# Deeper flight of row gathers in the attention stream: three indirect DMAs in the air over four landing semaphores per ring slot

A Trainium2 kernel in raw Bass, reviewed for correctness before it was run.

## The reference

~~~python
import numpy as np
import jax
import jax.numpy as jnp
def _softmax(x, axis=-1):
    return jax.nn.softmax(x, axis=axis)
def _gelu(x):
    return jax.nn.gelu(x, approximate=True)
def _silu(x):
    return jax.nn.silu(x)
def _sigmoid(x):
    return jax.nn.sigmoid(x)
def _layernorm(x, axis=-1, eps=1e-05):
    m = jnp.mean(x, axis=axis, keepdims=True)
    v = jnp.var(x, axis=axis, keepdims=True)
    return (x - m) / jnp.sqrt(v + eps)
def _scatter_add(tgt, idx, src, axis=0):
    return tgt.at[idx].add(src)
def _segment_sum(src, seg, n):
    return jax.ops.segment_sum(src, seg, n)
kernel_name = 'mk_gnn_preln_d4_gnn_r32_31e075'
def setup_inputs(seed: int=0):
    np.random.seed(seed)
    _w = jnp.asarray
    def _rec_inputs():
        import jax
        import jax.numpy as jnp
        _gk = jax.random.key(seed)
        x = -0.0003713 + 1 * jax.random.normal(jax.random.fold_in(_gk, 1), (3125, 128), jnp.float32)
        src = jax.random.randint(jax.random.fold_in(_gk, 2), (50000,), 0, 3125, jnp.int32)
        dst = jax.random.randint(jax.random.fold_in(_gk, 3), (50000,), 0, 3125, jnp.int32)
        _o = jnp.argsort(dst, stable=True)
        src = src[_o]
        dst = dst[_o]
        return (x, src, dst)
    x, src, dst = _rec_inputs()
    def _L0_gnn_setup():
        import jax, jax.numpy as jnp
        import numpy as np
        NUM_NODES = 3125
        NUM_EDGES = 50000
        D = 128
        key = jax.random.key(seed)
        k1, k2, k3, k4 = jax.random.split(key, 4)
        x = jax.random.normal(k1, (NUM_NODES, D), dtype=jnp.float32)
        W_lin = jax.random.normal(k2, (D, D), dtype=jnp.float32) * (1.0 / np.sqrt(D))
        W_agg = jax.random.normal(k3, (D, D), dtype=jnp.float32) * (1.0 / np.sqrt(D))
        edge_index = jax.random.randint(k4, (2, NUM_EDGES), 0, NUM_NODES, dtype=jnp.int64)
        return {'x': x, 'W_lin': W_lin, 'W_agg': W_agg, 'edge_index': edge_index}
    _L0_gnn_all = _L0_gnn_setup()
    _L0_gnn_in = {k: v for k, v in _L0_gnn_all.items() if k in ('W_lin', 'W_agg')}
    del _L0_gnn_all
    def _L1_gnn_setup():
        import jax, jax.numpy as jnp
        import numpy as np
        N, E = (50000, 18750)
        IN, H, M, OUT = (128, 256, 256, 128)
        def _sage(x, src, dst, W_l, b_l, W_r, n):
            agg = jax.ops.segment_sum(x[src], dst, num_segments=n)
            deg = jax.ops.segment_sum(jnp.ones((src.shape[0],), x.dtype), dst, num_segments=n)
            agg = agg / jnp.maximum(deg, 1.0)[:, None]
            return agg @ W_l.T + b_l + x @ W_r.T
        key = jax.random.key(seed)
        ks = jax.random.split(key, 20)
        def lin(k, o, i):
            s = 1.0 / np.sqrt(i)
            return jax.random.normal(k, (o, i), jnp.float32) * s
        inp = {'x': jax.random.normal(ks[0], (N, IN), jnp.float32), 'edge_index': jax.random.randint(ks[1], (2, E), 0, N, jnp.int64), 'W_l1': lin(ks[2], H, IN), 'b_l1': jnp.zeros((H,), jnp.float32), 'W_r1': lin(ks[3], H, IN), 'W_l2': lin(ks[4], H, H), 'b_l2': jnp.zeros((H,), jnp.float32), 'W_r2': lin(ks[5], H, H), 'res1_W': lin(ks[6], H, IN), 'res1_b': jnp.zeros((H,), jnp.float32), 'res2_W': lin(ks[7], H, IN), 'res2_b': jnp.zeros((H,), jnp.float32), 'fc1_W': lin(ks[8], M, H), 'fc1_b': jnp.zeros((M,), jnp.float32), 'fc2_W': lin(ks[9], M, M), 'fc2_b': jnp.zeros((M,), jnp.float32), 'fc3_W': lin(ks[10], OUT, M), 'fc3_b': jnp.zeros((OUT,), jnp.float32)}
        return inp
    _L1_gnn_all = _L1_gnn_setup()
    _L1_gnn_in = {k: v for k, v in _L1_gnn_all.items() if k in ('W_l1', 'b_l1', 'W_r1', 'W_l2', 'b_l2', 'W_r2', 'res1_W', 'res1_b', 'res2_W', 'res2_b', 'fc1_W', 'fc1_b', 'fc2_W', 'fc2_b', 'fc3_W', 'fc3_b')}
    del _L1_gnn_all
    def _L2_gnn_setup():
        import jax, jax.numpy as jnp
        import numpy as np
        N = 10000
        E = 20000
        D_IN = 128
        D_OUT = 128
        key = jax.random.key(seed)
        k1, k2, k3, k4, k5, k6, k7 = jax.random.split(key, 7)
        x = jax.random.normal(k1, (N, D_IN), dtype=jnp.float32)
        edge_index = jax.random.randint(k2, (2, E), 0, N, dtype=jnp.int64)
        s = 1.0 / np.sqrt(D_IN)
        W_self = jax.random.uniform(k3, (D_OUT, D_IN), minval=-s, maxval=s, dtype=jnp.float32)
        b_self = jax.random.uniform(k4, (D_OUT,), minval=-s, maxval=s, dtype=jnp.float32)
        W_nei = jax.random.uniform(k5, (D_OUT, D_IN), minval=-s, maxval=s, dtype=jnp.float32)
        b_nei = jax.random.uniform(k6, (D_OUT,), minval=-s, maxval=s, dtype=jnp.float32)
        return {'x': x, 'edge_index': edge_index, 'W_self': W_self, 'b_self': b_self, 'W_nei': W_nei, 'b_nei': b_nei}
    _L2_gnn_all = _L2_gnn_setup()
    _L2_gnn_in = {k: v for k, v in _L2_gnn_all.items() if k in ('W_self', 'b_self', 'W_nei', 'b_nei')}
    del _L2_gnn_all
    def _L3_gnn_setup():
        import jax, jax.numpy as jnp
        import numpy as np
        N = 3125
        E = 50000
        IN_DIM = 128
        OUT_DIM = 128
        H = 4
        HD = OUT_DIM // H
        NEG_SLOPE = 0.2
        EPS_SOFTMAX = 1e-08
        EPS_LN = 1e-05
        def _attention_aggregate(h_proj, sender, receiver, attn_vec, num_nodes):
            h_sender = h_proj[sender]
            h_receiver = h_proj[receiver]
            e = jnp.einsum('ehd,hd->eh', h_sender, attn_vec[:, :HD]) + jnp.einsum('ehd,hd->eh', h_receiver, attn_vec[:, HD:])
            e = jax.nn.leaky_relu(e, NEG_SLOPE)
            e_max = jax.ops.segment_max(e, receiver, num_segments=num_nodes)
            alpha = jnp.exp(e - e_max[receiver])
            alpha_sum = jax.ops.segment_sum(alpha, receiver, num_segments=num_nodes)
            alpha = alpha / (alpha_sum[receiver] + EPS_SOFTMAX)
            msg = h_sender * alpha[..., None]
            return jax.ops.segment_sum(msg, receiver, num_segments=num_nodes)
        key = jax.random.key(seed)
        ks = jax.random.split(key, 6)
        h = jax.random.normal(ks[0], (N, IN_DIM), dtype=jnp.float32)
        edge_index = jax.random.randint(ks[1], (2, E), 0, N, dtype=jnp.int32)
        W = jax.random.normal(ks[2], (IN_DIM, OUT_DIM), dtype=jnp.float32) / np.sqrt(IN_DIM)
        W_self = jax.random.normal(ks[3], (IN_DIM, OUT_DIM), dtype=jnp.float32) / np.sqrt(IN_DIM)
        a_in = jax.random.normal(ks[4], (H, 2 * HD), dtype=jnp.float32) * 0.01
        a_out = jax.random.normal(ks[5], (H, 2 * HD), dtype=jnp.float32) * 0.01
        bias = jnp.zeros((OUT_DIM,), dtype=jnp.float32)
        ln_gamma = jnp.ones((OUT_DIM,), dtype=jnp.float32)
        ln_beta = jnp.zeros((OUT_DIM,), dtype=jnp.float32)
        return {'h': h, 'edge_index': edge_index, 'W': W, 'W_self': W_self, 'a_in': a_in, 'a_out': a_out, 'bias': bias, 'ln_gamma': ln_gamma, 'ln_beta': ln_beta}
    _L3_gnn_all = _L3_gnn_setup()
    _L3_gnn_in = {k: v for k, v in _L3_gnn_all.items() if k in ('W', 'W_self', 'a_in', 'a_out', 'bias', 'ln_gamma', 'ln_beta')}
    del _L3_gnn_all
    return {'x': x, 'src': src, 'dst': dst, 'L0_gnn_W_lin': _L0_gnn_in['W_lin'], 'L0_gnn_W_agg': _L0_gnn_in['W_agg'], 'L1_gnn_W_l1': _L1_gnn_in['W_l1'], 'L1_gnn_b_l1': _L1_gnn_in['b_l1'], 'L1_gnn_W_r1': _L1_gnn_in['W_r1'], 'L1_gnn_W_l2': _L1_gnn_in['W_l2'], 'L1_gnn_b_l2': _L1_gnn_in['b_l2'], 'L1_gnn_W_r2': _L1_gnn_in['W_r2'], 'L1_gnn_res1_W': _L1_gnn_in['res1_W'], 'L1_gnn_res1_b': _L1_gnn_in['res1_b'], 'L1_gnn_res2_W': _L1_gnn_in['res2_W'], 'L1_gnn_res2_b': _L1_gnn_in['res2_b'], 'L1_gnn_fc1_W': _L1_gnn_in['fc1_W'], 'L1_gnn_fc1_b': _L1_gnn_in['fc1_b'], 'L1_gnn_fc2_W': _L1_gnn_in['fc2_W'], 'L1_gnn_fc2_b': _L1_gnn_in['fc2_b'], 'L1_gnn_fc3_W': _L1_gnn_in['fc3_W'], 'L1_gnn_fc3_b': _L1_gnn_in['fc3_b'], 'L2_gnn_W_self': _L2_gnn_in['W_self'], 'L2_gnn_b_self': _L2_gnn_in['b_self'], 'L2_gnn_W_nei': _L2_gnn_in['W_nei'], 'L2_gnn_b_nei': _L2_gnn_in['b_nei'], 'L3_gnn_W': _L3_gnn_in['W'], 'L3_gnn_W_self': _L3_gnn_in['W_self'], 'L3_gnn_a_in': _L3_gnn_in['a_in'], 'L3_gnn_a_out': _L3_gnn_in['a_out'], 'L3_gnn_bias': _L3_gnn_in['bias'], 'L3_gnn_ln_gamma': _L3_gnn_in['ln_gamma'], 'L3_gnn_ln_beta': _L3_gnn_in['ln_beta']}
def reference(x, src, dst, L0_gnn_W_lin, L0_gnn_W_agg, L1_gnn_W_l1, L1_gnn_b_l1, L1_gnn_W_r1, L1_gnn_W_l2, L1_gnn_b_l2, L1_gnn_W_r2, L1_gnn_res1_W, L1_gnn_res1_b, L1_gnn_res2_W, L1_gnn_res2_b, L1_gnn_fc1_W, L1_gnn_fc1_b, L1_gnn_fc2_W, L1_gnn_fc2_b, L1_gnn_fc3_W, L1_gnn_fc3_b, L2_gnn_W_self, L2_gnn_b_self, L2_gnn_W_nei, L2_gnn_b_nei, L3_gnn_W, L3_gnn_W_self, L3_gnn_a_in, L3_gnn_a_out, L3_gnn_bias, L3_gnn_ln_gamma, L3_gnn_ln_beta):
    import jax
    import jax.numpy as jnp
    def _L0_gnn_ref(x, W_lin, W_agg, edge_index):
        import jax, jax.numpy as jnp
        import numpy as np
        NUM_NODES = 3125
        NUM_EDGES = 50000
        D = 128
        row, col = (edge_index[0], edge_index[1])
        num_nodes = x.shape[0]
        msgs = x[row]
        summed = jax.ops.segment_sum(msgs, col, num_segments=num_nodes)
        count = jax.ops.segment_sum(jnp.ones((row.shape[0],), x.dtype), col, num_segments=num_nodes)[:, None]
        agg = summed / jnp.maximum(count, 1.0)
        out = agg @ W_agg.T + x @ W_lin.T
        norm = jnp.linalg.norm(out, axis=-1, keepdims=True)
        return out / jnp.maximum(norm, 1e-12)
    def _L1_gnn_ref(x, edge_index, W_l1, b_l1, W_r1, W_l2, b_l2, W_r2, res1_W, res1_b, res2_W, res2_b, fc1_W, fc1_b, fc2_W, fc2_b, fc3_W, fc3_b):
        import jax, jax.numpy as jnp
        import numpy as np
        N, E = (50000, 18750)
        IN, H, M, OUT = (128, 256, 256, 128)
        def _sage(x, src, dst, W_l, b_l, W_r, n):
            agg = jax.ops.segment_sum(x[src], dst, num_segments=n)
            deg = jax.ops.segment_sum(jnp.ones((src.shape[0],), x.dtype), dst, num_segments=n)
            agg = agg / jnp.maximum(deg, 1.0)[:, None]
            return agg @ W_l.T + b_l + x @ W_r.T
        src, dst = (edge_index[0], edge_index[1])
        n = x.shape[0]
        res1 = x @ res1_W.T + res1_b
        res2 = x @ res2_W.T + res2_b
        h = jax.nn.elu(_sage(x, src, dst, W_l1, b_l1, W_r1, n))
        h = jax.nn.elu(_sage(h, src, dst, W_l2, b_l2, W_r2, n)) + res1
        h = jax.nn.elu(h @ fc1_W.T + fc1_b)
        h = jax.nn.elu(h @ fc2_W.T + fc2_b) + res2
        return jax.nn.softplus(h @ fc3_W.T + fc3_b)
    def _L2_gnn_ref(x, edge_index, W_self, b_self, W_nei, b_nei):
        import jax, jax.numpy as jnp
        import numpy as np
        N = 10000
        E = 20000
        D_IN = 128
        D_OUT = 128
        row, col = (edge_index[0], edge_index[1])
        n = x.shape[0]
        m = x[col]
        summed = jax.ops.segment_sum(m, row, num_segments=n)
        cnt = jax.ops.segment_sum(jnp.ones((m.shape[0],), m.dtype), row, num_segments=n)
        nei = summed / (cnt[:, None] + 1e-12)
        h = x @ W_self.T + b_self + nei @ W_nei.T + b_nei
        return jax.nn.relu(h)
    def _L3_gnn_ref(h, edge_index, W, W_self, a_in, a_out, bias, ln_gamma, ln_beta):
        import jax, jax.numpy as jnp
        import numpy as np
        N = 3125
        E = 50000
        IN_DIM = 128
        OUT_DIM = 128
        H = 4
        HD = OUT_DIM // H
        NEG_SLOPE = 0.2
        EPS_SOFTMAX = 1e-08
        EPS_LN = 1e-05
        def _attention_aggregate(h_proj, sender, receiver, attn_vec, num_nodes):
            h_sender = h_proj[sender]
            h_receiver = h_proj[receiver]
            e = jnp.einsum('ehd,hd->eh', h_sender, attn_vec[:, :HD]) + jnp.einsum('ehd,hd->eh', h_receiver, attn_vec[:, HD:])
            e = jax.nn.leaky_relu(e, NEG_SLOPE)
            e_max = jax.ops.segment_max(e, receiver, num_segments=num_nodes)
            alpha = jnp.exp(e - e_max[receiver])
            alpha_sum = jax.ops.segment_sum(alpha, receiver, num_segments=num_nodes)
            alpha = alpha / (alpha_sum[receiver] + EPS_SOFTMAX)
            msg = h_sender * alpha[..., None]
            return jax.ops.segment_sum(msg, receiver, num_segments=num_nodes)
        n = h.shape[0]
        h_proj = (h @ W).reshape(n, H, HD)
        h_self = h @ W_self
        src, dst = (edge_index[0], edge_index[1])
        h_in = _attention_aggregate(h_proj, src, dst, a_in, n)
        h_out = _attention_aggregate(h_proj, dst, src, a_out, n)
        combined = h_self + h_in.reshape(n, -1) + h_out.reshape(n, -1) + bias
        mean = combined.mean(axis=-1, keepdims=True)
        var = combined.var(axis=-1, keepdims=True)
        normed = (combined - mean) * jax.lax.rsqrt(var + EPS_LN)
        return normed * ln_gamma + ln_beta
    edge_index = jnp.stack([src, dst])
    h = jnp.maximum(_layernorm(x, axis=-1), 0.0)
    x = x + _L0_gnn_ref(h, L0_gnn_W_lin, L0_gnn_W_agg, edge_index)
    h = jnp.maximum(_layernorm(x, axis=-1), 0.0)
    x = x + _L1_gnn_ref(h, edge_index, L1_gnn_W_l1, L1_gnn_b_l1, L1_gnn_W_r1, L1_gnn_W_l2, L1_gnn_b_l2, L1_gnn_W_r2, L1_gnn_res1_W, L1_gnn_res1_b, L1_gnn_res2_W, L1_gnn_res2_b, L1_gnn_fc1_W, L1_gnn_fc1_b, L1_gnn_fc2_W, L1_gnn_fc2_b, L1_gnn_fc3_W, L1_gnn_fc3_b)
    h = jnp.maximum(_layernorm(x, axis=-1), 0.0)
    x = x + _L2_gnn_ref(h, edge_index, L2_gnn_W_self, L2_gnn_b_self, L2_gnn_W_nei, L2_gnn_b_nei)
    h = jnp.maximum(_layernorm(x, axis=-1), 0.0)
    x = x + _L3_gnn_ref(h, edge_index, L3_gnn_W, L3_gnn_W_self, L3_gnn_a_in, L3_gnn_a_out, L3_gnn_bias, L3_gnn_ln_gamma, L3_gnn_ln_beta)
    return x
_drawn_inputs = setup_inputs
def setup_inputs(seed=0):
    import zlib
    import numpy as np
    out = dict(_drawn_inputs(seed))
    spreads = {'L1_gnn_b_l1': (0.0, 0.272),
     'L1_gnn_b_l2': (0.0, 0.284),
     'L1_gnn_res1_b': (0.0, 0.1),
     'L1_gnn_res2_b': (0.0, 0.1),
     'L1_gnn_fc1_b': (0.0, 0.304),
     'L1_gnn_fc2_b': (0.0, 0.1),
     'L1_gnn_fc3_b': (0.0, 0.1),
     'L3_gnn_bias': (0.0, 0.1),
     'L3_gnn_ln_gamma': (1.0, 0.2),
     'L3_gnn_ln_beta': (0.0, 0.1)}
    factors = {'L3_gnn_a_in': 30.098, 'L3_gnn_a_out': 31.387}
    for name, (base, spread) in spreads.items():
        noise = np.random.default_rng([zlib.crc32(name.encode()), seed]).standard_normal(out[name].shape)
        drawn = base * np.exp(spread * noise) if base else spread * noise
        out[name] = jnp.asarray(drawn.astype(out[name].dtype))
    for name, factor in factors.items():
        out[name] = (out[name] * factor).astype(out[name].dtype)
    return out
~~~

## The kernel before

This version passed the check below.

Parts that the change does not touch are left out, as marked.

~~~python
from contextlib import ExitStack
import numpy as np
import concourse.bass as bass
from concourse import mybir
F32 = mybir.dt.float32
F16 = mybir.dt.float16
BF16 = mybir.dt.bfloat16
I32 = mybir.dt.int32
ALU = mybir.AluOpType
ACT = mybir.ActivationFunctionType
AX_X = mybir.AxisListType.X
P = 128
N_NODES, N_EDGES, D = 3125, 50000, 128
TILES = -(-N_NODES // P)
NP_ = TILES * P
TAIL = N_NODES - (TILES - 1) * P
EP = 125
EC = N_EDGES // EP
GROUP = 8
SLOTS = 2 * GROUP
LAP = 4
BANDS = 2
BW = NP_ // BANDS
BQ = 4
CELLS = TILES * BANDS
BUCKETS = (TILES, CELLS)
# ... lines 27 to 29 left out
CH = tuple(chunk_bound(b) for b in BUCKETS)
CHUNKS = max(CH)
ST = tuple(c // SLOTS for c in CH)
GR = tuple(c // GROUP for c in CH)
LP = tuple(c // (GROUP * LAP) for c in CH)
SB = (0, ST[0])
GB = (0, GR[0])
CB = (0, CH[0])
LB = (0, LP[0])
AHEAD_OH, AHEAD_T = 3, 2
RING = 3
HALVES = 2 * RING
BLK = 400
NBLK = NP_ // BLK
HEADS, HD = 4, 32
H1 = 256
SC = 4 * HEADS
SPLIT = 3
ROW_ATT = D + SPLIT * HEADS
RING1 = 3
NEG_BIG = -float(2.0 ** 100)
BANK = 512
DEG_COL = NP_
LAST = BUCKETS[0] - 1
C_ID, C_TRI, C_TRII, C_IOTA, C_ONE, C_PID = 0, 128, 256, 384, 384 + CHUNKS, 384 + CHUNKS + 128
C_PICK = C_PID + 1
C_ALL = C_PICK + HEADS * P
BASE = 8
SIGNS = SPLIT * HEADS + 2 * BASE + BASE // 2
_W = [("L0_lin", D), ("L0_agg", D), ("l1", H1), ("r1", H1), ("l2", 2 * H1), ("r2", 2 * H1), ("res1", H1),
      ("res2", H1), ("fc1", 2 * H1), ("fc2", 2 * H1), ("fc3", 2 * D), ("L2_self", D), ("L2_nei", D),
      ("L3_W", D), ("L3_self", D), ("L3_WT", D)]
W_AT = {}
# ... lines 63 to 66 left out
W_ALL = _at
BCOL = {"b_l1": 0, "b_l2": 2, "res1": 4, "res2": 6, "fc1": 8, "fc2": 10}
B_ALL = 12
ROW = {"fc3": 0, "L2_self": 1, "L2_nei": 2, "L3_bias": 3, "gamma": 4, "beta": 5}
ROWS = 6
# ... lines 72 to 78 left out
def gnn_kernel(nc, edges, x_in, consts, steps, weights, bias_cols, bias_rows, attn, out):
    with ExitStack() as ctx:
        def sb(name, shape, dt=F32):
            return ctx.enter_context(nc.sbuf_tensor(name, shape, dt))
        def sem(name):
            return ctx.enter_context(nc.semaphore(name))
        def dram(name, shape, dt=F32):
            return nc.dram_tensor(name, shape, dt, kind="Internal").ap()
        PS = ctx.enter_context(nc.psum_tensor("PS", [P, 8 * BANK], F32))
# ... lines 88 to 96 left out
        W = sb("W", [P, W_ALL])
# ... lines 98 to 123 left out
        ACT_COLS = 3
# ... lines 125 to 159 left out
        RING_D, RING_S, RING_A = 4, 2, 4
        oh_d = [view(7200 + s * BW // 2, BW // 2).bitcast(F16) for s in range(RING_D)]
        oh_s = [view(10400 + s * GROUP * P // 2, GROUP * P // 2).bitcast(F16).rearrange("p (c j) -> p c j", j=GROUP)
                for s in range(RING_S)]
        stage = [view(11424 + s * BW // 2, BW // 2).bitcast(F16) for s in range(RING_A)]
        iota_8 = view(14624, GROUP * P // 2).bitcast(F16).rearrange("p (c j) -> p c j", j=GROUP)
        key_h = view(14624 + GROUP * P // 2, CHUNKS // 2).bitcast(F16)
        blk = view(20800, 8 * BLK).rearrange("p (x o c n) -> p x o c n", x=2, o=2, c=2)
        EDGE = [HEADS * c for c in CH]
        RING2 = LAP
        big = view(0, 9 * EDGE[1])
        OH = view(21056, SLOTS * P).rearrange("p (s e) -> p s e", s=SLOTS)
        sT = view(23104, SLOTS * P // 2).bitcast(BF16).rearrange("p (s e) -> p s e", s=SLOTS)
        ring1 = view(24128, RING1 * GROUP * ROW_ATT).rearrange("p (b j f) -> p b j f", b=RING1, j=GROUP)
        rT = view(27488, 2 * HEADS * P, TILES).rearrange("p (d h e) -> p d h e", d=2, h=HEADS)
        score = view(28928, TILES * SC).rearrange("p (t c) -> p t c", t=TILES)
        ring2 = big[:, 0:RING2 * GROUP * ROW_ATT].rearrange("p (b j f) -> p b j f", b=RING2, j=GROUP)
        G_flat = view(18816, SLOTS * ROW_ATT)
        OH_flat = view(21056, SLOTS * P)
        def heads(at, d):
            return big[:, at * EDGE[d]:(at + 1) * EDGE[d]].rearrange("p (h k) -> p h k", h=HEADS)
        def pairs(at, d):
            return big[:, at * EDGE[d]:(at + 2) * EDGE[d]].rearrange("p (q k) -> p q k", q=2 * HEADS)
        mrb = [big[:, 0:3 * e].bitcast(BF16).rearrange("p (s q k) -> p s q k", s=SPLIT, q=2 * HEADS) for e in EDGE]
        cmax = [heads(3, d) for d in range(2)]
        mr = [pairs(4, d) for d in range(2)]
        ex_rest = [heads(4, d) for d in range(2)]
        er = [pairs(6, d) for d in range(2)]
        exb = [big[:, 6 * e:6 * e + SPLIT * e // 2].bitcast(BF16).rearrange("p (s h k) -> p s h k", s=SPLIT, h=HEADS)
               for e in EDGE]
        ex = [heads(8, d) for d in range(2)]
        sender = [view(16128, e).rearrange("p (h k) -> p h k", h=HEADS) for e in EDGE]
        reset = [view(16128 + e, e // 2).rearrange("p (a k) -> p a k", a=2) for e in EDGE]
        comb = rdeg[:, :].rearrange("p (t f) -> p t f", t=TILES)
        sE = [a[:, 0:SPLIT * e // 2].bitcast(BF16).rearrange("p (k c) -> p k c", c=SPLIT * HEADS)
              for a, e in ((h[:, :, :].rearrange("p t f -> p (t f)"), EDGE[0]), (W, EDGE[1]))]
        low = [W[:, at:at + c].bitcast(BF16).rearrange("p (k n) -> p k n", n=2) for at, c in ((2688, CH[0]), (3104, CH[1]))]
        high = [W[:, at:at + c // 2].bitcast(BF16) for at, c in ((3552, CH[0]), (3760, CH[1]))]
        digit_i = view(18816, 4 * CHUNKS).bitcast(I32).rearrange("p (n k) -> p n k", n=4)
        figures = W[:, 3984:3984 + BASE // 2].bitcast(BF16)
        eq = OH_flat.bitcast(BF16).rearrange("p (g j e) -> p g j e", g=LAP, j=GROUP)
        steps_at = PS[:, 7 * BANK:7 * BANK + P]
        ex_at = PS[:, 7 * BANK + P:7 * BANK + P + RING2 * GROUP * HEADS].rearrange("p (k h) -> p k h", h=HEADS)
        OHw = G_flat[:, 0:GROUP * P].bitcast(BF16).rearrange("p (g j e) -> p g j e", g=2, j=GROUP)
        ohT = G_flat[:, 0:LAP * GROUP * P // 2].bitcast(BF16).rearrange("p (g j e) -> p g j e", g=LAP, j=GROUP)
        A = dram("A", [NP_, NP_], F16)
        order0 = dram("order0", [P * CH[0], 1], I32)
        T_att = [dram(f"T_att{d}", [NP_, ROW_ATT]) for d in range(2)]
        spill = dram("spill", [P, sum(CH) * ROW_ATT])
        dve_step, act_step, pool_step = sem("dve_step"), sem("act_step"), sem("pool_step")
        loaded_edges, loaded_consts, loaded_x = sem("loaded_edges"), sem("loaded_consts"), sem("loaded_x")
        loaded_w, loaded_b, loaded_steps = sem("loaded_w"), sem("loaded_b"), sem("loaded_steps")
        edges_again = sem("edges_again")
        zeros_ready, x_cleared = sem("zeros_ready"), sem("x_cleared")
        counts_ready, counts_summed = sem("counts_ready"), sem("counts_summed")
        chunks_ready, chunks_summed = sem("chunks_ready"), sem("chunks_summed")
        bounds_ready, tiles_summed = sem("bounds_ready"), sem("tiles_summed")
        prod_ready, prod_used = sem("prod_ready"), sem("prod_used")
        placed, addr_ready = sem("placed"), sem("addr_ready")
        eq_ready, payload_ready, perm0_used = sem("eq_ready"), sem("payload_ready"), sem("perm0_used")
        sorted_ready = sem("sorted_ready")
        pads_written, scattered, order0_here = sem("pads_written"), sem("scattered"), sem("order0_here")
        order0_ready = sem("order0_ready")
        apart_ready, apart_seen = sem("apart_ready"), sem("apart_seen")
        src_ready, dst_ready, chunk_done = sem("src_ready"), sem("dst_ready"), sem("chunk_done")
        cell_out, slot_free = sem("cell_out"), sem("slot_free")
        cell_counted, dst_summed, dst_read = sem("cell_counted"), sem("dst_summed"), sem("dst_read")
        a_written = [sem(f"a_written{s}") for s in range(RING_A)]
        strip_here = [sem(f"strip_here{s}") for s in range(RING)]
        half_here = [sem(f"half_here{s}") for s in range(HALVES)]
        strip_used, half_used, strip_counted = sem("strip_used"), sem("half_used"), sem("strip_counted")
        hi_ready, mid_rest, mid_ready, lo_ready = sem("hi_ready"), sem("mid_rest"), sem("mid_ready"), sem("lo_ready")
        agg_ready = sem("agg_ready")
        src_spread, src_turned, src_read = sem("src_spread"), sem("src_turned"), sem("src_read")
        table = {n: sem(f"table_{n}") for n in ("att0", "att1")}
        digits_ready = sem("digits_ready")
        round_done = sem("round_done")
        scatters_begun = sem("scatters_begun")
        var_ready, std_ready, rstd_ready = sem("var_ready"), sem("std_ready"), sem("rstd_ready")
        h_ready, hT_summed, hT_ready = sem("h_ready"), sem("hT_summed"), sem("hT_ready")
        out0_summed, square_ready = sem("out0_summed"), sem("square_ready")
        sumsq_ready, len_ready = sem("sumsq_ready"), sem("len_ready")
        lin_ready, exp_ready, clipped = sem("lin_ready"), sem("exp_ready"), sem("clipped")
        elu_done, act_done = sem("elu_done"), sem("act_done")
        h1_turned = sem("h1_turned")
        fc3_summed, z_ready, log_ready = sem("fc3_summed"), sem("z_ready"), sem("log_ready")
        out2_summed = sem("out2_summed")
        wx_summed, wx_ready = sem("wx_summed"), sem("wx_ready")
        proj_summed, proj_ready = sem("proj_summed"), sem("proj_ready")
        score_summed, parts_ready = sem("score_summed"), sem("parts_ready")
        self_summed, self_ready = sem("self_summed"), sem("self_ready")
        rT_summed, rT_ready = sem("rT_summed"), sem("rT_ready")
        sT_summed, sT_ready = sem("sT_summed"), sem("sT_ready")
        masked_ready, reduced = sem("masked_ready"), sem("reduced")
        recv_summed, mr_ready, mrb_ready = sem("recv_summed"), sem("mr_ready"), sem("mrb_ready")
        scores_here, scores_brought = sem("scores_here"), sem("scores_brought")
        landed1 = [[sem(f"landed1_{b}_{q}") for q in range(2)] for b in range(RING1)]
        spilled1 = [sem(f"spilled1_{b}") for b in range(RING1)]
        oh_again, turned, ohT_ready = sem("oh_again"), sem("turned"), sem("ohT_ready")
        er_summed, er_ready = sem("er_summed"), sem("er_ready")
        arg_ready, ex_ready, exb_ready = sem("arg_ready"), sem("ex_ready"), sem("exb_ready")
        ex_here = sem("ex_here")
        back = [sem(f"back{i}") for i in range(RING2)]
        oh_third, oh_cast, scaled_ready = sem("oh_third"), sem("oh_cast"), sem("scaled_ready")
        weighed, weighted_done, den_ready = sem("weighed"), sem("weighted_done"), sem("den_ready")
        x_final, stored = sem("x_final"), sem("stored")
        dve_link = linker(nc.vector, dve_step)
        pool_link = linker(nc.gpsimd, pool_step)
        act_link = linker(nc.scalar, act_step)
        block = ctx.enter_context(nc.Block())
        SORT = 7 * BANK
        COUNT, EARLIER, TOTAL, UPTO = SORT, SORT + CELLS, SORT + 2 * CELLS, SORT + 2 * CELLS + 1
        PROD = 4
        def place_views(d):
            m, s, pr, ev, cl, cm, ed = place_at[d]
            c = BUCKETS[d]
            return (view(m, c * EC // 2, EP).bitcast(F16), view(s, c * EC // 2, EP).bitcast(F16),
                    view(pr, PROD * EC, EP).rearrange("p (a b) -> p a b", a=PROD),
                    view(ev, 3 * EC, EP).bitcast(I32).rearrange("p (a b) -> p a b", a=3),
                    view(cl, EC // 2, EP).bitcast(F16), view(cm, CH[d], c),
                    view(ed, 2 * EC, EP).bitcast(I32).rearrange("p (a b) -> p a b", a=2))
        def place_dve(v, d):
            c = BUCKETS[d]
            masks, scan, prod, ev_i, cell_h, past, e_i = place_views(d)
            src_i, dst_i = e_i[:, 0, :], e_i[:, 1, :]
            m3 = masks.rearrange("p (t j) -> p t j", t=c)
            s3 = scan.rearrange("p (t j) -> p t j", t=c)
            if d == 0:
                dve_link(v.tensor_scalar(ev_i[:, 0, :], dst_i, 7, None, ALU.arith_shift_right))
                dve_link(v.tensor_copy(cell_h, ev_i[:, 0, :]))
            else:
                v.tensor_scalar(ev_i[:, 0, :], src_i, 7, None, ALU.arith_shift_right)
                dve_link(v.tensor_scalar(ev_i[:, 1, :], dst_i, float(BW), None, ALU.is_ge))
                dve_link(v.scalar_tensor_tensor(cell_h, ev_i[:, 0, :], float(BANDS), ev_i[:, 1, :], ALU.mult, ALU.add))
            for t in range(c):
                last = v.tensor_scalar(m3[:, t, :], cell_h, float(t), None, ALU.is_equal)
            dve_link(last)
            dve_link(v.tensor_tensor_scan(scan, masks, masks, 0.0, ALU.add, ALU.max))
            end, n, before, first, upto, chunks = (cnt[0:EP, i, 0:c] for i in range(6))
            dve_link(v.tensor_copy(end, s3[:, :, EC - 1]))
            v.tensor_copy(before[:, 1:c], end[:, 0:c - 1])
            dve_link(v.memset(before[:, 0:1], 0.0))
            v.tensor_tensor(n, end, before, ALU.subtract).then_inc(counts_ready, 1)
            v.wait_ge(counts_summed, d_turn(d))
            n_i, k_i = cnt_i[0:EP, 0, 0:c], cnt_i[0:EP, 1, 0:c]
            dve_link(v.tensor_scalar(n_i, PS[0:EP, COUNT:COUNT + c], float(P - 1), float(P), ALU.add, ALU.max))
            dve_link(v.tensor_scalar(k_i, n_i, 7, None, ALU.arith_shift_right))
            dve_link(v.tensor_copy(chunks, k_i))
            dve_link(v.tensor_tensor(before, PS[0:EP, EARLIER:EARLIER + c], before, ALU.subtract))
            dve_link(v.tensor_scalar(col_i[0:c, 0:1], PS[0:c, TOTAL:TOTAL + 1], float(P - 1), float(P), ALU.add, ALU.max))
            dve_link(v.tensor_scalar(col_i[0:c, 1:2], col_i[0:c, 0:1], 7, None, ALU.arith_shift_right))
            v.tensor_copy(col[0:c, 0:1], col_i[0:c, 1:2]).then_inc(chunks_ready, 1)
            v.wait_ge(chunks_summed, d_turn(d))
            dve_link(v.tensor_copy(col[0:c, 1:2], PS[0:c, UPTO:UPTO + 1]))
            v.tensor_scalar(past, iota[0:c, 0:CH[d]], col[0:c, 1:2], None, ALU.is_ge).then_inc(bounds_ready, 1)
            dve_link(v.tensor_tensor_scan(upto, chunks, chunks, 0.0, ALU.add, ALU.max))
            dve_link(v.tensor_tensor(first, upto, chunks, ALU.subtract))
            dve_link(v.tensor_scalar(first, first, float(P), -1.0, ALU.mult, ALU.add))
            dve_link(v.tensor_tensor(first, first, before, ALU.add))
            v.wait_ge(tiles_summed, d_turn(d))
            cell = PS[:, SORT:SORT + CH[d]]
            if d == 0:
                v.tensor_copy(tile_off[0:1, d, 0:CH[d]], cell[0:1, :])
                dve_link(v.tensor_copy(chunk_tile[:, d, 0:CH[d]], cell))
            else:
                cell_i = idx[:, 1, :]
                dve_link(v.tensor_copy(cell_i, cell))
                dve_link(v.tensor_scalar(cell_turn, cell_i[0:1, :], BANDS - 1, None, ALU.bitwise_and))
                dve_link(v.scalar_tensor_tensor(cell_turn, cell_turn, float(BQ * BANK), cell_i[0:1, :], ALU.mult, ALU.add))
                v.tensor_scalar(cell_turn, cell_turn, 1.0, None, ALU.add)
                v.tensor_copy(cell_end, upto[0:1, :])
                v.tensor_scalar(tile_off[0:1, d, :], cell_i[0:1, :], 1, None, ALU.arith_shift_right)
                dve_link(v.tensor_scalar(key[:, 1, :].bitcast(I32), cell_i, 1, None, ALU.arith_shift_right))
                v.memset(cell_end[:, CELLS - 1:CELLS], CH[d])
                dve_link(v.tensor_copy(chunk_tile[:, d, :], key[:, 1, :].bitcast(I32)))
            v.tensor_scalar(tile_sel[:, d, 0:CH[d]], chunk_tile[0:TILES, d, 0:CH[d]], pid[0:TILES, :], None, ALU.is_equal)
            done = prod_before(d)
            for t in range(c):
                if done + t >= PROD:
                    v.wait_ge(prod_used, done + t - PROD + 1)
                v.scalar_tensor_tensor(prod[:, t % PROD, :], s3[:, t, :], first[:, t:t + 1], m3[:, t, :],
                                       ALU.add, ALU.mult).then_inc(prod_ready, 1)
            a, b, v0, v1 = (sort_v[:, i, :] for i in range(4))
            if d == 0:
                dve_link(v.tensor_scalar(ev_i[:, 0, :], dst_i, P - 1, None, ALU.bitwise_and))
                dve_link(v.tensor_scalar(ev_i[:, 1, :], src_i, 256.0, 1.0, ALU.mult, ALU.add))
                dve_link(v.tensor_tensor(packed, ev_i[:, 0, :], ev_i[:, 1, :], ALU.add))
            else:
                dve_link(v.tensor_scalar(ev_i[:, 0, :], src_i, P - 1, None, ALU.bitwise_and))
                v.tensor_scalar(v1, ev_i[:, 0, :], 1.0, None, ALU.add)
                dve_link(v.scalar_tensor_tensor(v0, ev_i[:, 1, :], -float(BW), dst_i, ALU.mult, ALU.add))
                dve_link(v.tensor_scalar(v0, v0, 1.0, None, ALU.add))
# ... lines 352 to 506 left out
        HT_BLOCKS = -(-TILES // 4)
# ... lines 508 to 517 left out
        DEG_PIECES = HT_BLOCKS
# ... lines 519 to 576 left out
        HT_DONE = 3 * HT_BLOCKS
# ... lines 578 to 590 left out
        SPLITS = ((0, 8), (8, 16), (16, TILES))
        TURNS = 2 * HT_BLOCKS
        SPLIT_FROM = {1: 0, 2: len(SPLITS) + TURNS}
# ... lines 594 to 660 left out
        def h1_turn_pe(t):
            for n in range(TURNS):
                c, m = n // HT_BLOCKS, n % HT_BLOCKS
                bank = n % 8
# ... lines 665 to 679 left out
        def h1_split_act(a):
# ... lines 681 to 684 left out
            def mid(n):
                _, left, p = h1_of(n)
                a.wait_ge(mid_rest, H1_MID + n + 1)
                a.copy(p[1], left).then_inc(mid_ready, 1)
            for n in range(TURNS + 1):
                if n < TURNS:
                    hi(n)
                if n:
                    mid(n - 1)
        def h1_split_dve(v):
# ... lines 695 to 698 left out
            def lo(n):
                _, left, p = h1_of(n)
                v.wait_ge(mid_ready, H1_MID + n + 1)
                v.tensor_tensor(p[2], left, p[1], ALU.subtract).then_inc(lo_ready, 1)
            for n in range(TURNS + 1):
                if n < TURNS:
                    mid(n)
                if n:
                    lo(n - 1)
        H1_LO = 1 + len(SPLITS)
        def wide_pe(t):
            t.wait_ge(lo_ready, H1_LO + TURNS)
            w = BW // BQ
            for n in range(BANDS * TILES):
# ... lines 713 to 820 left out
        PAIRS = NBLK // 2
# ... lines 822 to 864 left out
        QUAD = 4
        UNITS = 2 * GROUP // QUAD
# ... lines 867 to 956 left out
            dve_link(last)
            dve_link(v.tensor_tensor(cmax[d], mr[d][:, 0:HEADS, :], mr[d][:, HEADS:, :], ALU.max))
            v.wait_ge(recv_summed, d + 1)
            recv = PS[:, 0:4 * BANK].rearrange("p (h k) -> p h k", h=HEADS)[:, :, 0:CH[d]]
            v.tensor_copy(mr[d][:, HEADS:, :], recv)
            dve_link(v.tensor_tensor(mr[d][:, 0:HEADS, :], recv, cmax[d], ALU.add))
            v.scalar_tensor_tensor(mr[d][:, 0:HEADS, :], mr[d][:, 0:HEADS, :], 0.2, mr[d][:, 0:HEADS, :], ALU.mult, ALU.max) \
                .then_inc(mr_ready, 1)
            v.tensor_tensor(sender[d], sE[d][:, :, 0:HEADS].rearrange("p k h -> p h k"),
                            sE[d][:, :, HEADS:2 * HEADS].rearrange("p k h -> p h k"), ALU.add).then_inc(mr_ready, 1)
            v.wait_ge(mr_ready, 2 * d + 2)
            dve_link(v.tensor_tensor(sender[d], sender[d], sE[d][:, :, 2 * HEADS:].rearrange("p k h -> p h k"), ALU.add))
            for k in range(SPLIT):
                dve_link(v.tensor_copy(mrb[d][:, k, :, :], mr[d]))
                if k < SPLIT - 1:
                    dve_link(v.tensor_tensor(mr[d], mr[d], mrb[d][:, k, :, :], ALU.subtract))
            v.nop().then_inc(mrb_ready, 1)
            n0 = GB[d]
            def one_hot(i, b):
                n = n0 + LAP * i + b
                v.wait_ge(turned, n + 1)
                c = bass.ds((i * LAP + b) * GROUP, GROUP)
                v.tensor_tensor(eq[:, b % LAP, :, :], steps_at.unsqueeze(1).to_broadcast([P, GROUP, P]),
                                key[:, d, c].unsqueeze(2).to_broadcast([P, GROUP, P]), ALU.is_equal) \
                    .then_inc(oh_again, 1)
            def take(i, b):
                n = n0 + LAP * i + b
                v.wait_ge(er_summed, LAP + n + 1)
                c = bass.ds((i * LAP + b) * GROUP, GROUP)
                at = (4 + b % 2) * BANK
                v.tensor_reduce(er[d][:, :, c].rearrange("p q k -> p k q"),
                                PS[:, at:at + 24 * GROUP].rearrange("p (k s q) -> p k q s", s=SPLIT, q=8), AX_X,
                                ALU.add).then_inc(er_ready, 1)
            for b in range(AHEAD_OH):
                one_hot(0, b)
            with v.Fori(0, LP[d] - 1) as i:
                for b in range(LAP):
                    one_hot(i, b + AHEAD_OH)
                    take(i, b)
            for b in range(LAP):
                if b + AHEAD_OH < LAP:
                    one_hot(LP[d] - 1, b + AHEAD_OH)
                take(LP[d] - 1, b)
            v.wait_ge(er_ready, 2 + GB[d] + GR[d])
            dve_link(v.tensor_tensor(ex[d], sender[d], er[d][:, HEADS:, :], ALU.add))
            dve_link(v.scalar_tensor_tensor(ex[d], ex[d], 0.2, ex[d], ALU.mult, ALU.max))
            dve_link(v.tensor_tensor(ex[d], ex[d], er[d][:, 0:HEADS, :], ALU.subtract))
            v.tensor_scalar(ex[d], ex[d], 0.0, None, ALU.min).then_inc(arg_ready, 1)
        def guard_pe(t, d):
            t.wait_ge(reduced, 2 + UNITS * (GB[d] + GR[d]))
            for hd in range(HEADS):
                last = t.matmul(PS[:, hd * BANK:hd * BANK + CH[d]], rT[:, d, hd, :], tile_sel[:, d, 0:CH[d]],
                                start=True, stop=True)
            last.then_inc(recv_summed, 1)
            t.wait_ge(mrb_ready, d + 1)
            n0 = GB[d]
            def turn(i, b):
                n = n0 + LAP * i + b
                t.wait_ge(oh_again, n + 1)
                t.wait_ge(ohT_ready, n + 1)
                bank = PS[:, (b % LAP) * BANK:(b % LAP + 1) * BANK].bitcast(BF16)
                for j in range(GROUP):
                    last = t.transpose(bank[:, j * P:(j + 1) * P], eq[:, b % LAP, j, :], ident_b[:, :])
                last.then_inc(turned, 1)
            def take(i, b):
                n = n0 + LAP * i + b
                t.wait_ge(ohT_ready, LAP + n + 1)
                t.wait_ge(er_ready, n + 1)
                for j in range(GROUP):
                    at = (4 + b % 2) * BANK + 24 * j
                    k = bass.ds((i * LAP + b) * GROUP + j, 1)
                    last = t.matmul(PS[:, at:at + 24].rearrange("p (s q) -> p s q", s=SPLIT), ohT[:, b, j, :],
                                    mrb[d][:, :, :, k].rearrange("p s q k -> p s (q k)"), start=True, stop=True)
                last.then_inc(er_summed, 1)
            for b in range(AHEAD_T):
                turn(0, b)
            with t.Fori(0, LP[d] - 1) as i:
                for b in range(LAP):
                    turn(i, b + AHEAD_T)
                    take(i, b)
            for b in range(LAP):
                if b + AHEAD_T < LAP:
                    turn(LP[d] - 1, b + AHEAD_T)
                take(LP[d] - 1, b)
        def guard_act(a, d):
            with a.Fori(0, LP[d]) as i:
                for b in range(LAP):
                    n = GB[d] + LAP * i + b
                    a.wait_ge(turned, LAP + n + 1)
                    a.wait_ge(er_summed, n + 1)
                    bank = PS[:, b * BANK:(b + 1) * BANK].bitcast(BF16)
                    a.copy(ohT[:, b, :, :], bank.rearrange("p (j e) -> p j e", j=GROUP)).then_inc(ohT_ready, 1)
            a.wait_ge(arg_ready, d + 1)
            a.activation(ex[d], ex[d], ACT.Exp).then_inc(ex_ready, 1)
        ALL_GROUPS = sum(GR)
        FLYING = 2
        PER = GROUP // FLYING
        def stream_pool(p):
            def gather(n):
                d, b = int(n >= GR[0]), n % RING1
                if n == 0:
                    p.wait_ge(order0_ready, 1)
                    for name in ("att0", "att1"):
                        p.wait_ge(table[name], 32)
                if n >= RING1:
                    p.wait_ge(spilled1[b], 16 * (n // RING1))
                    p.wait_ge(scores_here, n - RING1 + 1)
                for j in range(GROUP):
                    k = (n - GB[d]) * GROUP + j
                    if n:
                        p.wait_ge(landed1[(n - (j < FLYING)) % RING1][j % FLYING],
                                  16 * (PER * ((n - (j < FLYING)) // RING1) + (j - FLYING) % GROUP // FLYING + 1))
                    elif j >= FLYING:
                        p.wait_ge(landed1[0][j % FLYING], 16 * (j // FLYING))
                    p.indirect_dma_start(out=ring1[:, b, j, :], out_offset=None, in_=T_att[d][:, :],
                                         in_offset=bass.IndirectOffsetOnAxis(ap=idx[:, d, k:k + 1], axis=0)) \
                        .then_inc(landed1[b][j % FLYING], 16)
            def keep(n):
                d, b = int(n >= GR[0]), n % RING1
                g = (n - GB[d]) * GROUP
                for q in range(FLYING):
                    p.wait_ge(landed1[b][q], 16 * PER * (n // RING1 + 1))
                p.tensor_copy(sE[d][:, g:g + GROUP, :], ring1[:, b, :, D:]).then_inc(scores_here, 1)
            for n in range(ALL_GROUPS):
                gather(n)
                if n:
                    keep(n - 1)
            keep(ALL_GROUPS - 1)
        def spill_sp(sp):
            with sp.Fori(0, ALL_GROUPS // RING1) as i:
                for b in range(RING1):
                    for q in range(FLYING):
                        sp.wait_ge(landed1[b][q], 16 * PER * (i + 1))
                    c = bass.ds((i * RING1 + b) * (GROUP * ROW_ATT), GROUP * ROW_ATT)
                    sp.dma_start(spill[:, c], ring1[:, b, :, :].rearrange("p j f -> p (j f)")) \
                        .then_inc(spilled1[b], 16)
        def weighted_dve(v, d):
            v.wait_ge(ex_ready, d + 1)
            rest = ex[d]
            for k in range(SPLIT):
                dve_link(v.tensor_copy(exb[d][:, k, :, :], rest))
                if k < SPLIT - 1:
                    dve_link(v.tensor_tensor(ex_rest[d], rest, exb[d][:, k, :, :], ALU.subtract))
                    rest = ex_rest[d]
            v.nop().then_inc(exb_ready, 1)
            with v.Fori(0, LP[d]) as i:
                v.wait_ge(scaled_ready, GB[d] + RING2 * i + 1)
                k = bass.ds(i * (RING2 * GROUP), RING2 * GROUP)
                v.tensor_copy(ex_at, ex[d][:, :, k].rearrange("p h k -> p k h")).then_inc(ex_here, 1)
                v.wait_ge(ex_here, LB[d] + i + 1)
                for b in range(RING2):
                    half = b % 2
                    n = GB[d] + RING2 * i + b
                    v.wait_ge(weighed, n + RING2 - 1)
                    c = bass.ds((i * RING2 + b) * GROUP, GROUP)
                    v.tensor_tensor(OH[:, half * GROUP:(half + 1) * GROUP, :],
                                    steps_at.unsqueeze(1).to_broadcast([P, GROUP, P]),
                                    key[:, d, c].unsqueeze(2).to_broadcast([P, GROUP, P]), ALU.is_equal) \
                        .then_inc(oh_third, 1)
                    v.wait_ge(back[b], 16 * (LB[d] + i + 1))
                    g = ring2[:, b, :, 0:D].rearrange("p j (h f) -> p j h f", h=HEADS)
                    v.tensor_tensor(g, g, ex_at[:, b * GROUP:(b + 1) * GROUP, :].unsqueeze(3)
                                    .to_broadcast([P, GROUP, HEADS, HD]), ALU.mult).then_inc(scaled_ready, 1)
        def weighted_act(a, d):
            for b in range(RING1):
                a.wait_ge(spilled1[b], 16 * len(range(b, GB[d] + GR[d], RING1)))
            def bring(i, b):
                a.wait_ge(weighed, GB[d] + RING2 * i + b + 1)
                c = bass.ds((GB[d] + i * RING2 + b) * (GROUP * ROW_ATT), GROUP * ROW_ATT)
                a.dma_start(ring2[:, b, :, :].rearrange("p j f -> p (j f)"), spill[:, c]).then_inc(back[b], 16)
            def cast(i, b):
                a.wait_ge(oh_third, GB[d] + RING2 * i + b + 1)
                half = b % 2
                c = bass.ds((i * RING2 + b) * GROUP, GROUP)
                a.copy(exs[:, half, :, :].rearrange("p j (s h) -> p s h j", s=SPLIT), exb[d][:, :, :, c])
                a.copy(OHw[:, half, :, :], OH[:, half * GROUP:(half + 1) * GROUP, :]).then_inc(oh_cast, 1)
            for b in range(RING2 - 1):
                bring(0, b)
            with a.Fori(0, LP[d] - 1) as i:
                for b in range(RING2):
                    cast(i, b)
                    bring(i + 1 if b else i, (b - 1) % RING2)
            for b in range(RING2):
                cast(LP[d] - 1, b)
                if b == 0:
                    bring(LP[d] - 1, RING2 - 1)
        def weighted_pe(t, d):
            clear_psum(t)
            with t.Fori(0, LP[d]) as i:
                for b in range(RING2):
                    c = bass.ds((i * RING2 + b) * GROUP, GROUP)
                    tiles = load_tiles(t, d, c)
                    n = GB[d] + RING2 * i + b
                    t.wait_ge(scaled_ready, n + 2)
                    for j in range(GROUP):
                        s = (b % 2) * GROUP + j
                        add_to(t, PS[:, bass.ds(tiles[j] * P, P)], OH[:, s, :], ring2[:, b, j, 0:D])
                    t.wait_ge(oh_cast, n + 1)
                    for j in range(GROUP):
                        at = bass.ds(tiles[j] * (SPLIT * HEADS) + DEG_COL, SPLIT * HEADS)
                        last = add_to(t, PS[:, at], OHw[:, b % 2, j, :], exs[:, b % 2, j, :])
                    last.then_inc(weighed, 1)
            t.wait_ge(weighed, RING2 + GB[d] + GR[d])
            t.drain().then_inc(weighted_done, 1)
        def weighted_out_dve(v, d):
            v.wait_ge(weighted_done, d + 1)
            n = TILES * HEADS
            den = rden[:, 0, :]
            dve_link(v.tensor_reduce(den.rearrange("p (t h) -> p t h", h=HEADS), PS[:, DEG_COL:DEG_COL + SPLIT * n]
                                     .rearrange("p (t s h) -> p t h s", s=SPLIT, h=HEADS), AX_X, ALU.add))
            dve_link(v.tensor_scalar(den, den, 1e-8, None, ALU.add))
            dve_link(v.reciprocal(rden[:, 1, :], den))
            hv = h[:, :, :].rearrange("p t (h f) -> p (t h) f", h=HEADS)
            dve_link(v.tensor_tensor(hv, PS[:, 0:NP_].rearrange("p (n f) -> p n f", f=HD),
                                     rden[:, 1, :].unsqueeze(2).to_broadcast([P, n, HD]), ALU.mult))
            dve_link(v.tensor_tensor(comb, comb, h[:, :, :], ALU.add))
            v.nop().then_inc(den_ready, 1)
        @block.sync
        def _(sp):
            sp.dma_start(place_views(1)[6], edges.rearrange("k (p j) -> p k j", p=EP)).then_inc(loaded_edges, 16)
            sp.dma_start(cst[:, :], consts).then_inc(loaded_consts, 16)
            sp.dma_start(steps_h, steps).then_inc(loaded_steps, 16)
            sp.wait_ge(x_cleared, 1)
            with sp.Fori(0, TILES - 1) as i:
                sp.dma_start(x[:, bass.ds(i, 1), :].rearrange("p t f -> p (t f)"), x_in[bass.ds(i * P, P), :]) \
                    .then_inc(loaded_x, 16)
            sp.dma_start(x[0:TAIL, TILES - 1, :], x_in[(TILES - 1) * P:N_NODES, :]).then_inc(loaded_x, 16)
# ... lines 1184 to 1349 left out
        def _(t):
# ... lines 1351 to 1376 left out
            SUMS_A_STRIP = 4
            DEGREES_FROM = HT_BLOCKS + 3 + -(-TILES // SUMS_A_STRIP)
# ... lines 1379 to 1416 left out
            SPREAD_FROM = HT_BLOCKS + 4
# ... lines 1418 to 1488 left out
def pack_consts():
# ... lines 1490 to 1501 left out
    for digit, values in ((node % BASE, BASE), (node // BASE % BASE, BASE), (node // BASE ** 2, BASE // 2)):
        other = np.where(digit[None, :] != np.arange(values)[:, None], NEG_BIG, 0.0)
        c[at:at + values, C_PICK:C_ALL] = np.tile(other, (1, HEADS))
# ... lines 1505 to 1530 left out
def kernel(**inp):
# ... lines 1532 to 1537 left out
    arrays = {"edges": np.stack([g("src"), g("dst")]), "x_in": g("x"), "consts": pack_consts(),
              "steps": np.tile(np.arange(BW, dtype=np.float16), (P, 1)),
              "weights": pack_weights(g), "bias_cols": pack_bias_cols(g), "bias_rows": np.stack([g(n) for n in rows]),
              "attn": pack_attn(g)}
    ap = {n: nc.dram_tensor(n, a.shape, mybir.dt.from_np(a.dtype), kind="ExternalInput").ap()
          for n, a in arrays.items()}
    out = nc.dram_tensor("out", [N_NODES, D], F32, kind="ExternalOutput").ap()
# ... lines 1545 to 1548 left out
~~~

## The change

The attention layer fetches one table row per edge with indirect DMAs issued from GpSimd, and until now kept two of them in flight. This change keeps three in flight to hide more of the fixed cost of each DMA. It spreads a group's eight gathers over four semaphores per ring slot, so that no two gathers in flight share one. The waits in the gather, in the score copy and in the spill are recounted for two gathers per semaphore per group.

~~~diff
--- before.py
+++ after.py
@@ -252,9 +252,9 @@
         sT_summed, sT_ready = sem("sT_summed"), sem("sT_ready")
         masked_ready, reduced = sem("masked_ready"), sem("reduced")
         recv_summed, mr_ready, mrb_ready = sem("recv_summed"), sem("mr_ready"), sem("mrb_ready")
         scores_here, scores_brought = sem("scores_here"), sem("scores_brought")
-        landed1 = [[sem(f"landed1_{b}_{q}") for q in range(2)] for b in range(RING1)]
+        landed1 = [[sem(f"landed1_{b}_{q}") for q in range(4)] for b in range(RING1)]
         spilled1 = [sem(f"spilled1_{b}") for b in range(RING1)]
         oh_again, turned, ohT_ready = sem("oh_again"), sem("turned"), sem("ohT_ready")
         er_summed, er_ready = sem("er_summed"), sem("er_ready")
         arg_ready, ex_ready, exb_ready = sem("arg_ready"), sem("ex_ready"), sem("exb_ready")
@@ -1048,10 +1048,10 @@
                     a.copy(ohT[:, b, :, :], bank.rearrange("p (j e) -> p j e", j=GROUP)).then_inc(ohT_ready, 1)
             a.wait_ge(arg_ready, d + 1)
             a.activation(ex[d], ex[d], ACT.Exp).then_inc(ex_ready, 1)
         ALL_GROUPS = sum(GR)
-        FLYING = 2
-        PER = GROUP // FLYING
+        FLYING, TURNS = 3, 4
+        PER = GROUP // TURNS
         def stream_pool(p):
             def gather(n):
                 d, b = int(n >= GR[0]), n % RING1
                 if n == 0:
@@ -1063,19 +1063,19 @@
                     p.wait_ge(scores_here, n - RING1 + 1)
                 for j in range(GROUP):
                     k = (n - GB[d]) * GROUP + j
                     if n:
-                        p.wait_ge(landed1[(n - (j < FLYING)) % RING1][j % FLYING],
-                                  16 * (PER * ((n - (j < FLYING)) // RING1) + (j - FLYING) % GROUP // FLYING + 1))
+                        p.wait_ge(landed1[(n - (j < FLYING)) % RING1][(j - FLYING) % TURNS],
+                                  16 * (PER * ((n - (j < FLYING)) // RING1) + (j - FLYING) % GROUP // TURNS + 1))
                     elif j >= FLYING:
-                        p.wait_ge(landed1[0][j % FLYING], 16 * (j // FLYING))
+                        p.wait_ge(landed1[0][j - FLYING & TURNS - 1], 16 * ((j - FLYING) // TURNS + 1))
                     p.indirect_dma_start(out=ring1[:, b, j, :], out_offset=None, in_=T_att[d][:, :],
                                          in_offset=bass.IndirectOffsetOnAxis(ap=idx[:, d, k:k + 1], axis=0)) \
-                        .then_inc(landed1[b][j % FLYING], 16)
+                        .then_inc(landed1[b][j % TURNS], 16)
             def keep(n):
                 d, b = int(n >= GR[0]), n % RING1
                 g = (n - GB[d]) * GROUP
-                for q in range(FLYING):
+                for q in range(TURNS):
                     p.wait_ge(landed1[b][q], 16 * PER * (n // RING1 + 1))
                 p.tensor_copy(sE[d][:, g:g + GROUP, :], ring1[:, b, :, D:]).then_inc(scores_here, 1)
             for n in range(ALL_GROUPS):
                 gather(n)
@@ -1084,9 +1084,9 @@
             keep(ALL_GROUPS - 1)
         def spill_sp(sp):
             with sp.Fori(0, ALL_GROUPS // RING1) as i:
                 for b in range(RING1):
-                    for q in range(FLYING):
+                    for q in range(TURNS):
                         sp.wait_ge(landed1[b][q], 16 * PER * (i + 1))
                     c = bass.ds((i * RING1 + b) * (GROUP * ROW_ATT), GROUP * ROW_ATT)
                     sp.dma_start(spill[:, c], ring1[:, b, :, :].rearrange("p j f -> p (j f)")) \
                         .then_inc(spilled1[b], 16)
~~~

## The check

The check is the build for the chip, then a run in the instruction-level simulator with its race detector on. The run must end, and the outputs must be finite and agree with the reference within bounds. The ways it can end:

A. it passes
B. a data race: two accesses to the same memory (SBUF, PSUM or DRAM) that nothing orders, a PSUM bank conflict among them
C. a semaphore race: a wait that different increments can meet, or an increment or clear that is not ordered with a wait and can change what the wait sees
D. deadlock or hang: instructions wait on each other for ever, whether the build finds the cycle, the simulator stops, or the run times out
E. NaN or inf turns up in an output or on the way
F. wrong values: finite, but they differ from the reference by more than the check allows
G. a read of memory that was never written or still holds another tile's data, or an access out of bounds
H. the build refuses the kernel: no space, an operand or instruction that the hardware rules do not allow, or a check of the builder such as low-precision accumulation
I. the chip stops the program with an error

## The review, before the run

**Gather window.** Gather `j` must wait for the gather three places back.
- For `j >= 3` that is `j-3` in the same group, on semaphore `(j-3) % 4`. The wait value is `16*(2*(n//3) + (j-3)//4 + 1)`.
- For `j = 0, 1, 2` it is gather 5, 6, 7 of group `n-1`. `(j - FLYING) % TURNS` gives 1, 2, 3, and `(j-3) % 8 // 4 + 1` gives 2. Both match.
- For `n == 0`, `j - FLYING & TURNS - 1` parses as `(j-3) & 3`, and the value is right.

**Shared increments.** Gathers `j` and `j+4` share a semaphore. Gather `j+3` is issued only after `j` has landed, so `j+4` can never fill `j`'s count. This satisfies the DMA page's rule (Trainium skill, "DMA: Bandwidth & Descriptors") against two DMAs in flight on one semaphore.

**Group completion.** `keep` and `spill_sp` wait for `16 * PER * (trip + 1)` on all four semaphores. PER is 2, and each semaphore gets two increments of 16 per group. Safe.

**Ring reuse.** `spilled1[b]` and `scores_here` still guard a slot before its next gather. Safe.

**Semaphore budget.** `landed1` grows from 6 to 12. The visible total stays below the 256 on the core, of which some are reserved.

**The name TURNS.** This is the place that deserves the least trust. `gnn_kernel` already holds `TURNS = 2 * HT_BLOCKS`. With `TILES = 25`, `HT_BLOCKS = 7` and that value is 14. The new `FLYING, TURNS = 3, 4` is in the same function scope, so it rebinds the same variable.

`h1_turn_pe`, `h1_split_act`, `h1_split_dve` and `wide_pe` are closures that read TURNS when called. The engine bodies that call them come after the rebinding, starting at `@block.sync`. All four therefore see 4.

`SPLIT_FROM = {1: 0, 2: len(SPLITS) + TURNS}` is evaluated where it stands, before the rebinding. It keeps `3 + 14 = 17`.

**Effect in layer 1.** `for n in range(TURNS)` now turns only `n = 0..3`, which is `c = 0`, `m = 0..3`. That is tiles 0 to 15 of the first feature half. The rest of the first half and the whole second half are never transposed or split.

The shortened loops agree with each other. `t.wait_ge(lo_ready, H1_LO + TURNS)` becomes `4 + 4 = 8`, which the four `lo` steps reach. `wide_pe` goes on and multiplies the adjacency with parts that were not written for this layer. They may hold either old arena contents or unwritten bytes, so NaN or garbage may already flow here. The bytes' earlier owners are in omitted lines.

**Effect in layer 2.** The three-part split uses the same chain of `hi_ready`, `mid_rest`, `mid_ready` and `lo_ready`, offset by `SPLIT_FROM[2] = 17`.
- Before layer 2, layer 1's three splits and the four turns add only 7 to each count, where 17 is expected. L0's own share is the same before and after.
- The first layer-2 `hi` raises its count by one, and the split has only `len(SPLITS) = 3` steps.
- A DVE wait for the count after 17 is therefore about ten increments short, and no later instruction supplies them.
- DVE stops there. ACT, waiting on `mid_rest`, and PE, waiting on `lo_ready`, stop behind it.

The omitted split bodies are inferred from the offset's name and the visible `h1` versions. No reading of `SPLIT_FROM` makes 17 consistent with four turns.

**Order of failures.** The hang comes before layer 3, so the new gather code is never reached. A stop on NaN in `wide_pe` would come sooner. A race is less likely: `lo_ready = 8` follows the earlier DVE and ACT work in program order. Wrong values need the run to end, which the counts forbid.

Chances: A 3%, B 6%, C 2%, D 66%, E 12%, F 4%, G 5%, H 1%, I 1%.

Forecast: D

## The result

The version produced NaN or inf.

~~~text
NonfiniteError: h has 15 nan elements, 0.091552734375%
~~~

## The repair

A later version passed the same check. Against the failing version:

~~~diff
--- before.py
+++ after.py
@@ -1043,55 +1043,55 @@
                 for b in range(LAP):
                     n = GB[d] + LAP * i + b
                     a.wait_ge(turned, LAP + n + 1)
                     a.wait_ge(er_summed, n + 1)
                     bank = PS[:, b * BANK:(b + 1) * BANK].bitcast(BF16)
                     a.copy(ohT[:, b, :, :], bank.rearrange("p (j e) -> p j e", j=GROUP)).then_inc(ohT_ready, 1)
             a.wait_ge(arg_ready, d + 1)
             a.activation(ex[d], ex[d], ACT.Exp).then_inc(ex_ready, 1)
         ALL_GROUPS = sum(GR)
-        FLYING, TURNS = 3, 4
-        PER = GROUP // TURNS
+        FLYING = 2
+        PER = GROUP // FLYING
         def stream_pool(p):
             def gather(n):
                 d, b = int(n >= GR[0]), n % RING1
                 if n == 0:
                     p.wait_ge(order0_ready, 1)
                     for name in ("att0", "att1"):
                         p.wait_ge(table[name], 32)
                 if n >= RING1:
                     p.wait_ge(spilled1[b], 16 * (n // RING1))
                     p.wait_ge(scores_here, n - RING1 + 1)
                 for j in range(GROUP):
                     k = (n - GB[d]) * GROUP + j
                     if n:
-                        p.wait_ge(landed1[(n - (j < FLYING)) % RING1][(j - FLYING) % TURNS],
-                                  16 * (PER * ((n - (j < FLYING)) // RING1) + (j - FLYING) % GROUP // TURNS + 1))
+                        p.wait_ge(landed1[(n - (j < FLYING)) % RING1][j % FLYING],
+                                  16 * (PER * ((n - (j < FLYING)) // RING1) + (j - FLYING) % GROUP // FLYING + 1))
                     elif j >= FLYING:
-                        p.wait_ge(landed1[0][j - FLYING & TURNS - 1], 16 * ((j - FLYING) // TURNS + 1))
+                        p.wait_ge(landed1[0][j % FLYING], 16 * (j // FLYING))
                     p.indirect_dma_start(out=ring1[:, b, j, :], out_offset=None, in_=T_att[d][:, :],
                                          in_offset=bass.IndirectOffsetOnAxis(ap=idx[:, d, k:k + 1], axis=0)) \
-                        .then_inc(landed1[b][j % TURNS], 16)
+                        .then_inc(landed1[b][j % FLYING], 16)
             def keep(n):
                 d, b = int(n >= GR[0]), n % RING1
                 g = (n - GB[d]) * GROUP
-                for q in range(TURNS):
+                for q in range(FLYING):
                     p.wait_ge(landed1[b][q], 16 * PER * (n // RING1 + 1))
                 p.tensor_copy(sE[d][:, g:g + GROUP, :], ring1[:, b, :, D:]).then_inc(scores_here, 1)
             for n in range(ALL_GROUPS):
                 gather(n)
                 if n:
                     keep(n - 1)
             keep(ALL_GROUPS - 1)
         def spill_sp(sp):
             with sp.Fori(0, ALL_GROUPS // RING1) as i:
                 for b in range(RING1):
-                    for q in range(TURNS):
+                    for q in range(FLYING):
                         sp.wait_ge(landed1[b][q], 16 * PER * (i + 1))
                     c = bass.ds((i * RING1 + b) * (GROUP * ROW_ATT), GROUP * ROW_ATT)
                     sp.dma_start(spill[:, c], ring1[:, b, :, :].rearrange("p j f -> p (j f)")) \
                         .then_inc(spilled1[b], 16)
         def weighted_dve(v, d):
             v.wait_ge(ex_ready, d + 1)
             rest = ex[d]
             for k in range(SPLIT):
                 dve_link(v.tensor_copy(exb[d][:, k, :, :], rest))
~~~

## Which parts matter

Each of these was run through the same check:

- only the part of the repair at lines 1052 to 1053 (from `FLYING, TURNS = 3, 4`) of the failing version: was refused by the build ("IndexError: list index out of range /   line 1545, in kernel: gnn_kernel(nc, *ap.values(), out) /   line 1174, in gnn_kernel: @block.sync")
- the repair without its part at lines 1067 to 1073 (from `p.wait_ge(landed1[(n - (j < FLYING)) % RING1][(j - FLYING) % TURNS],`) of the failing version: was refused by the build ("IndexError: list index out of range /   line 1210, in gnn_kernel: @block.gpsimd /   line 1232, in _: stream_pool(p)")
- the repair without its part at lines 1077 to 1077 (from `for q in range(TURNS):`) of the failing version: was refused by the build ("IndexError: list index out of range /   line 1210, in gnn_kernel: @block.gpsimd /   line 1232, in _: stream_pool(p)")
- the repair without its part at lines 1088 to 1088 (from `for q in range(TURNS):`) of the failing version: was refused by the build ("IndexError: list index out of range /   line 1545, in kernel: gnn_kernel(nc, *ap.values(), out) /   line 1174, in gnn_kernel: @block.sync")
- only the part of the repair at lines 1067 to 1073 (from `p.wait_ge(landed1[(n - (j < FLYING)) % RING1][(j - FLYING) % TURNS],`) of the failing version: produced NaN or inf, as before
- only the part of the repair at lines 1077 to 1077 (from `for q in range(TURNS):`) of the failing version: produced NaN or inf, as before

## Why

**The fault.** `FLYING, TURNS = 3, 4` stands in the body of `gnn_kernel`, where `TURNS = 2 * HT_BLOCKS` already stood. It rebinds that name instead of making a new one.

With 25 tiles, `HT_BLOCKS` is 7, so the old value is 14. `h1_turn_pe`, `h1_split_act`, `h1_split_dve` and `wide_pe` read `TURNS` when they are called. The engine bodies begin at `@block.sync`, after the rebinding, so those functions see 4.

**Why nothing stops the short loops.** Only turns 0 to 3 of 14 are made. By `c, m = n // HT_BLOCKS, n % HT_BLOCKS` these have `c` = 0 and `m` = 0 to 3. By the review's reading of a block as four tiles, that is 16 of the 25 tiles of one feature half.

The wait `t.wait_ge(lo_ready, H1_LO + TURNS)` shrinks to 4 + 4 = 8 with the loops, so PE passes it. `wide_pe` still runs `for n in range(BANDS * TILES)`. Its body is left out, but by that trip count it then reads parts of h1 that ten turns should have written.

**The message.** 15 elements at 0.091552734375% make 16384 = 128 × 128, the size of one tile of nodes by features. A matmul operand in `wide_pe` taken from memory of `h` fits, but that body is left out.

15 in 16384 suggests old bytes read under another dtype. Suppose the old bytes were fp32 with half the values zero after a ReLU, read as bf16. Half the elements would be low halves, half of those non-zero, and 1 in 256 of those would have an all-ones exponent, which gives about 16. This is a consistent estimate, not a proof: the dtype and the earlier owner are not shown.

**What the runs decide.**
- Putting back only lines 1052 to 1053 gives `IndexError: list index out of range`, not an undefined name. Another `TURNS`, larger than the four semaphores of a `landed1` row, is therefore in scope.
- Restoring only lines 1067 to 1073 leaves FLYING at 3, so `landed1[b][j % FLYING]` never increments index 3, yet `keep` and `spill_sp` wait on it. The attention stream could not get past its first group, and NaN still came first. The new gather waits are not its source.
- Restoring only line 1077 also leaves the NaN.

**The repair.** Removing the rebinding at lines 1052 to 1053 cures the fault, since `TURNS` is 14 again everywhere. The parts at lines 1067, 1077 and 1088 have nothing to do with the NaN. They must go along because they use the name, and with 14 they index past `landed1`. The list of four semaphores per slot stays, with two unused.

The repair also returns to two gathers in flight, so no run shows whether three over four semaphores are correct. The smallest change that would keep them is a fresh name in place of the new `TURNS` (not run). The hang that the review predicted in the layer-2 split, ten increments short, was not reached either.

## On a chip

It would do harm on a chip: `TURNS` is fixed while the kernel is built, so the same shortened instruction streams would run and `wide_pe` would sum parts that this layer never wrote. The later count that stays at 17 might also hang it, which no run shows. This rests on the code alone.

## The review in hindsight

The review named the cause, the rebinding of `TURNS` from 14 to 4, and the buffers it leaves unfilled, but chose D and gave E 12%.

Its ordering was right: "The hang comes before layer 3, so the new gather code is never reached. A stop on NaN in `wide_pe` would come sooner." It had just worked out that `lo_ready` reaches 8, so `wide_pe` runs before any layer-2 wait. The first failure was then decided by what the unfilled parts held.

The step that went wrong is the weighing. Ranking D so far ahead assumed, with nothing printed to support it, that those bytes would read as finite. It had itself written that they "hold either old arena contents or unwritten bytes". Old bytes read under a narrower dtype can be NaN. The kernel does bitcast `h` to BF16, in the first entry of `sE`, which shows that its memory serves under two dtypes. Where the parts lie is in left-out lines, so certainty was not available, but E deserved the larger share.

Its check of the three-deep gather window is contradicted by no run, though none confirms it either.

## What to carry to other kernels

When a change adds a name inside a long builder function, search the whole function for that name, closures included: a nested function reads the value that stands when it is called, not when it was defined. A rebound trip count can shorten the producing loops and their semaphore wait together, so the wait passes and the consumer reads data that was never produced. When one cause has several symptoms, order them by the first instruction that would meet one. In the simulator, a read of unfilled or stale bytes ahead of a short wait can come out as NaN before any hang.
